# A change to a kernel

A Trainium2 kernel in Tile for eight cores. Each change is traced through the code before it is run; then its result is given, and at the end why.

## The inputs

From the reference program:

~~~python
kernel_name = 'mk_flamingo_gated_d1_seqx_r4_47a221'
~~~

The reference program's inputs, by name, type and shape, before any split over the cores:

~~~text
x: bfloat16 [8, 512, 256]
ctx_1024: bfloat16 [8, 512, 256]
mask_Bx1x1xS2_ff0: bfloat16 [8, 1, 1, 512]
g_xattn: bfloat16 [1]
g_ffn: bfloat16 [1]
L0_xattn_cq_w: bfloat16 [256, 256]
L0_xattn_cq_b: bfloat16 [256]
L0_xattn_ck_w: bfloat16 [256, 256]
L0_xattn_ck_b: bfloat16 [256]
L0_xattn_cv_w: bfloat16 [256, 256]
L0_xattn_cv_b: bfloat16 [256]
L0_xattn_co_w: bfloat16 [256, 256]
L0_xattn_co_b: bfloat16 [256]
L0_xattn_co_g: bfloat16 [256]
L0_xattn_co_be: bfloat16 [256]
L0_xattn_sq_w: bfloat16 [256, 256]
L0_xattn_sq_b: bfloat16 [256]
L0_xattn_sk_w: bfloat16 [256, 256]
L0_xattn_sk_b: bfloat16 [256]
L0_xattn_sv_w: bfloat16 [256, 256]
L0_xattn_sv_b: bfloat16 [256]
L0_xattn_so_w: bfloat16 [256, 256]
L0_xattn_so_b: bfloat16 [256]
L0_xattn_so_g: bfloat16 [256]
L0_xattn_so_be: bfloat16 [256]
L0_xattn_fi_w: bfloat16 [256, 1024]
L0_xattn_fi_b: bfloat16 [1024]
L0_xattn_fo_w: bfloat16 [1024, 256]
L0_xattn_fo_b: bfloat16 [256]
L0_xattn_fo_g: bfloat16 [256]
L0_xattn_fo_be: bfloat16 [256]
L0_ffn_rms_weight: bfloat16 [256]
L0_ffn_gate_w: bfloat16 [8, 256]
L0_ffn_w1: bfloat16 [8, 896, 256]
L0_ffn_w2: bfloat16 [8, 256, 896]
L0_ffn_w3: bfloat16 [8, 896, 256]
~~~

## The kernel

This version passes the check below. Lines that stand in the diff are not repeated here, as marked.

~~~python
from concourse import mybir
import concourse.bass as bass
from concourse.masks import make_identity
BF = mybir.dt.bfloat16
F32 = mybir.dt.float32
A = mybir.ActivationFunctionType
O = mybir.AluOpType
# ... lines 8 to 13 stand in the diff
        "x": (c, None, None),
        "ctx_1024": (c, None, None),
        "mask_Bx1x1xS2_ff0": (c, None, None, None),
    }
def kernel(tc, ins, outs):
    nc = tc.nc
    out = outs[0]
    xin = ins["x"][0]
    ctx = ins["ctx_1024"][0]
    L = lambda n: ins["L0_xattn_" + n]
    M = lambda n: ins["L0_ffn_" + n]
    with (
        tc.sbuf_pool(name="const", bufs=1) as cp,
        tc.sbuf_pool(name="work", bufs=2) as wp,
        tc.psum_pool(name="psum", bufs=1) as pp,
        nc.allow_low_precision(reason="bf16 operands"),
        nc.allow_non_contiguous_dma(reason="small vectors"),
    ):
        def ps_s():
# ... lines 33 to 326 stand in the diff
                    nc.tensor.matmul(s[:, 0:512], lhsT=w1T[:, e, d, i * 128:(i + 1) * 128], rhs=hT[:, d, :], start=(d == 0), stop=(d == 1))
                for d in range(ND):
# ... lines 329 to 341 stand in the diff
        with tc.collective(replica_groups=[list(range(8))], shared_outs=[every], sems=1) as cc:
            (recv,) = cc.sems
            inc = cc.remote_dma_broadcast_einops(every, yN[:], remote_sem=recv, repeat="R p f -> S p R f")
            cc.wait_inc(recv, inc, acquire=[every])
        for r in range(8):
            nc.sync.dma_start(out=out[r].rearrange("(c p) f -> p c f", p=128), in_=every[:, r, :].rearrange("p (c f) -> p c f", f=D))
~~~

## The check

Each version is built for the chip and then run in the instruction-level simulator with its race detector on. The run must end, and the outputs must be finite and agree with the reference within bounds. A version can fail by a data race, a semaphore race, a deadlock, NaN or inf, wrong values, a read of memory that it has not written, or a refusal by the build. The simulator fills memory that was never written with NaN and refuses most reads of bytes that still belong to an earlier tile. Tile gives a tile its slot at its first write; tiles of one tag take their slots in the order in which the code first writes them, while other ready work may be reordered; a deadlock over slots is found when the kernel is built.

## Change 1, to the kernel above

~~~diff
--- before.py
+++ after.py
@@ -8,6 +8,7 @@
 AX = mybir.AxisListType
 T, D, H, DH, F, E, I = 512, 256, 16, 16, 1024, 8, 896
 NT, ND = 4, 2
+HT = 256
 def input_shard_spec():
     c = ("core_a", "core_b", "hbm")
     return {
@@ -33,294 +34,444 @@
             return pp.tile([128, 1024], F32, name="ps_s", tag="s", bufs=2)
         def ps_m(dt=F32):
             return pp.tile([128, 512 if dt == F32 else 1024], dt, name="ps_m", tag="m", bufs=2)
+        def ps_v():
+            return pp.tile([128, 512], F32, name="ps_v", tag="v", bufs=2)
+        W = {}
+        def ptile(shape, dt, name):
+            return wp.tile(shape, dt, name=name, tag="P", bufs=12)
+        def loadw(n, eng):
+            if n in ("cv_w", "sv_w"):
+                W[n] = cp.tile([128, ND, D], BF, name="W" + n)
+            else:
+                W[n] = ptile([128, ND, D], BF, "W" + n)
+            eng.dma_start(out=W[n][:], in_=L(n)[:, :].rearrange("(c p) f -> p c f", p=128))
         xN = cp.tile([128, NT, D], BF, name="xN")
-        nc.sync.dma_start(out=xN[:], in_=xin.rearrange("(c p) f -> p c f", p=128))
-        ctxN = cp.tile([128, NT, D], BF, name="ctxN")
-        nc.scalar.dma_start(out=ctxN[:], in_=ctx.rearrange("(c p) f -> p c f", p=128))
-        W = {}
-        for n in ("cq_w", "ck_w", "cv_w", "sq_w", "sk_w", "sv_w"):
-            W[n] = cp.tile([128, ND, D], BF, name="W" + n)
-            nc.sync.dma_start(out=W[n][:], in_=L(n)[:, :].rearrange("(c p) f -> p c f", p=128))
-        vnames = ["cq_b", "ck_b", "sq_b", "sk_b"]
-        rows = cp.tile([4, D], BF, name="rows")
-        for i, n in enumerate(vnames):
-            nc.scalar.dma_start(out=rows[i:i + 1, :], in_=L(n)[None, :])
-        rows2 = cp.tile([8, D], BF, name="rows2")
+        ctxT = cp.tile([128, ND, T], BF, name="ctxT")
+        nc.sync.dma_start_transpose(out=ctxT[:], in_=ctx[:, :])
+        nc.scalar.dma_start(out=xN[:], in_=xin.rearrange("(c p) f -> p c f", p=128))
+        loadw("ck_w", nc.sync)
+        loadw("cq_w", nc.scalar)
+        rowt = ptile([8, 4, D], BF, "rowt")
+        rows = rowt[0:4, 0, :]
+        rows2 = rowt[0:7, 1, :]
+        gw = rowt[0:8, 2, :]
+        fib = rowt[0:8, 3, 0:128]
+        for i, n in enumerate(["cq_b", "ck_b", "sq_b", "sk_b"]):
+            (nc.sync if i % 2 else nc.scalar).dma_start(out=rows[i:i + 1, :], in_=L(n)[None, :])
+        loadw("cv_w", nc.sync)
+        mk = cp.tile([128, NT], BF, name="mk")
+        nc.gpsimd.dma_start(out=mk[:], in_=ins["mask_Bx1x1xS2_ff0"][0, 0, 0].rearrange("(c p) -> p c", p=128))
         for i, n in enumerate(["co_g", "co_be", "so_g", "so_be", "cv_b", "sv_b"]):
-            nc.scalar.dma_start(out=rows2[i:i + 1, :], in_=L(n)[None, :])
-        nc.scalar.dma_start(out=rows2[6:7, :], in_=M("rms_weight")[None, :])
-        nc.scalar.dma_start(out=rows2[7:8, :], in_=M("rms_weight")[None, :])
-        fib = cp.tile([8, 128], BF, name="fib")
-        nc.scalar.dma_start(out=fib[:], in_=L("fi_b")[:].rearrange("(a b) -> a b", b=128))
-        brow = cp.tile([1, 3, D], BF, name="brow")
+            nc.sync.dma_start(out=rows2[i:i + 1, :], in_=L(n)[None, :])
+        nc.sync.dma_start(out=rows2[6:7, :], in_=M("rms_weight")[None, :])
+        for n in ("sq_w", "sk_w", "sv_w"):
+            loadw(n, nc.sync)
+        brow = ptile([1, 3, D], BF, "brow")
         for i, n in enumerate(["co_b", "so_b", "fo_b"]):
-            nc.scalar.dma_start(out=brow[:, i, :], in_=L(n)[None, :])
-        mk = cp.tile([128, NT], BF, name="mk")
-        nc.scalar.dma_start(out=mk[:], in_=ins["mask_Bx1x1xS2_ff0"][0, 0, 0].rearrange("(c p) -> p c", p=128))
-        gcol = cp.tile([128, 2], BF, name="gcol")
-        nc.scalar.dma_start(out=gcol[:, 0:1], in_=ins["g_xattn"][None, :].to_broadcast([128, 1]))
-        nc.scalar.dma_start(out=gcol[:, 1:2], in_=ins["g_ffn"][None, :].to_broadcast([128, 1]))
-        fog = cp.tile([128, 2, D], BF, name="fog")
-        nc.scalar.dma_start(out=fog[:, 0, :], in_=L("fo_g")[None, :].to_broadcast([128, D]))
-        nc.scalar.dma_start(out=fog[:, 1, :], in_=L("fo_be")[None, :].to_broadcast([128, D]))
+            nc.gpsimd.dma_start(out=brow[:, i, :], in_=L(n)[None, :])
         Wo = {}
+        Wf = {}
         for n in ("co_w", "so_w"):
             Wo[n] = cp.tile([128, 4, D], BF, name="W" + n)
-            nc.gpsimd.memset(Wo[n][:], 0.0)
+            nc.vector.memset(Wo[n][:], 0.0)
             for j in range(4):
                 nc.sync.dma_start(
                     out=Wo[n][32 * j:32 * j + 16, :, :],
                     in_=L(n)[:, :].rearrange("(g j r) n -> j r g n", g=4, j=4)[j])
+            Wf[n] = ptile([128, ND, D], BF, "Wf" + n)
+            nc.sync.dma_start(out=Wf[n][:], in_=L(n)[:, :].rearrange("(c p) f -> p c f", p=128))
+        bct = cp.tile([128, 2, D], BF, name="bct")
+        bcs = ptile([128, 4, D], BF, "bcs")
+        BC = {}
+        for n, t in (("co_g", bct[:, 0, :]), ("so_g", bct[:, 1, :]), ("co_be", bcs[:, 0, :]), ("so_be", bcs[:, 1, :]), ("fo_g", bcs[:, 2, :]), ("fo_be", bcs[:, 3, :])):
+            nc.gpsimd.dma_start(out=t, in_=L(n)[None, :].to_broadcast([128, D]))
+            BC[n] = t
+        gcol = cp.tile([128, 2], BF, name="gcol")
+        nc.gpsimd.dma_start(out=gcol[:, 0:1], in_=ins["g_xattn"][None, :].to_broadcast([128, 1]))
+        nc.gpsimd.dma_start(out=gcol[:, 1:2], in_=ins["g_ffn"][None, :].to_broadcast([128, 1]))
+        nc.sync.dma_start(out=fib, in_=L("fi_b")[:].rearrange("(a b) -> a b", b=128))
+        nc.sync.dma_start(out=gw, in_=M("gate_w")[:, :])
         Wfi = cp.tile([128, ND, F], BF, name="Wfi")
         nc.sync.dma_start(out=Wfi[:], in_=L("fi_w")[:, :].rearrange("(c p) f -> p c f", p=128))
         Wfo = cp.tile([128, 8, D], BF, name="Wfo")
         nc.sync.dma_start(out=Wfo[:], in_=L("fo_w")[:, :].rearrange("(c p) f -> p c f", p=128))
-        gw = cp.tile([8, D], BF, name="gw")
-        nc.sync.dma_start(out=gw[:], in_=M("gate_w")[:, :])
         w1T = cp.tile([128, E, ND, I], BF, name="w1T")
         w3T = cp.tile([128, E, ND, I], BF, name="w3T")
         w2T = cp.tile([128, E, 7, D], BF, name="w2T")
         for e in range(E):
-            for h in range(ND):
-                nc.sync.dma_start_transpose(out=w1T[:, e, h, :], in_=M("w1")[e][:, h * 128:(h + 1) * 128])
-                nc.sync.dma_start_transpose(out=w3T[:, e, h, :], in_=M("w3")[e][:, h * 128:(h + 1) * 128])
-            for c in range(7):
-                nc.sync.dma_start_transpose(out=w2T[:, e, c, :], in_=M("w2")[e][:, c * 128:(c + 1) * 128])
+            nc.sync.dma_start_transpose(out=w1T[:, e, :, :], in_=M("w1")[e])
+            nc.sync.dma_start_transpose(out=w3T[:, e, :, :], in_=M("w3")[e])
+            nc.sync.dma_start_transpose(out=w2T[:, e, :, :], in_=M("w2")[e])
         idf = cp.tile([128, 128], F32, name="idf")
         make_identity(nc, idf[:])
         idb = cp.tile([128, 128], BF, name="idb")
         nc.vector.tensor_copy(idb[:], idf[:])
-        ones_row = cp.tile([1, 128], BF, name="ones_row")
-        nc.vector.memset(ones_row[:], 1.0)
         mhalf = cp.tile([128, NT], F32, name="mhalf")
         nc.vector.memset(mhalf[:], -0.5)
-        def padw(n):
-            t = cp.tile([128, ND, H, 32], BF, name="P" + n)
-            nc.gpsimd.memset(t[:], 0.0)
-            for c in range(ND):
-                nc.vector.tensor_copy(t[:, c, :, 0:16], W[n][:, c, :].rearrange("p (h r) -> p h r", r=16))
-            return t
-        Pw = {n: padw(n) for n in ("cq_w", "ck_w", "sq_w", "sk_w")}
-        prow = cp.tile([4, H, 32], BF, name="prow")
-        nc.vector.memset(prow[:], 0.0)
-        nc.vector.tensor_copy(prow[:, :, 0:16], rows[:].rearrange("p (h r) -> p h r", r=16))
-        qkb = cp.tile([128, 4, 4], F32, name="qkb")
-        tp = ps_m(BF)
-        for g in range(4):
-            nc.tensor.transpose(tp[:, 4 * g:4 * g + 4], prow[:, 4 * g:4 * g + 4, :].rearrange("p h r -> p (h r)"), idb[0:4, 0:4])
-        nc.vector.tensor_copy(qkb[:].rearrange("p g v -> p (g v)"), tp[:, 0:16])
-        vcol = cp.tile([128, ND, 8], F32, name="vcol")
-        vcolb = cp.tile([128, ND, 8], BF, name="vcolb")
-        tp = ps_m(BF)
-        for c in range(ND):
-            nc.tensor.transpose(tp[:, 8 * c:8 * c + 8], rows2[:, c * 128:(c + 1) * 128], idb[0:8, 0:8])
-        for c in range(ND):
-            nc.tensor.transpose(tp[:, 16 + 8 * c:24 + 8 * c], gw[:, c * 128:(c + 1) * 128], idb[0:8, 0:8])
-        nc.tensor.transpose(tp[:, 32:40], fib[:], idb[0:8, 0:8])
-        nc.vector.tensor_copy(vcol[:].rearrange("p c v -> p (c v)"), tp[:, 0:16])
-        nc.vector.tensor_copy(vcolb[:].rearrange("p c v -> p (c v)"), tp[:, 0:16])
-        gwT = cp.tile([128, ND, E], F32, name="gwT")
-        nc.vector.tensor_copy(gwT[:].rearrange("p c v -> p (c v)"), tp[:, 16:32])
-        fibc = cp.tile([128, 8], F32, name="fibc")
-        nc.vector.tensor_copy(fibc[:], tp[:, 32:40])
-        emask = cp.tile([128, NT], F32, name="emask")
-        nc.scalar.activation(emask[:], mk[:], A.Exp)
-        tg = cp.tile([128, 2], F32, name="tg")
-        nc.scalar.activation(tg[:], gcol[:], A.Tanh)
-        foG = cp.tile([128, 2, D], F32, name="foG")
-        nc.vector.tensor_scalar(out=foG[:], in0=fog[:], scalar1=tg[:, 0:1], scalar2=None, op0=O.mult)
-        ob = {}
-        for n, i, v in (("co_w", 0, 4), ("so_w", 1, 5)):
-            Wfull = wp.tile([128, ND, D], BF, name="Wf" + n, tag="Wf")
-            nc.sync.dma_start(out=Wfull[:], in_=L(n)[:, :].rearrange("(c p) f -> p c f", p=128))
-            pb = ps_m()
-            for c in range(ND):
-                nc.tensor.matmul(pb[0:1, 0:D], lhsT=vcolb[:, c, v:v + 1], rhs=Wfull[:, c, :], start=(c == 0), stop=False)
-            nc.tensor.matmul(pb[0:1, 0:D], lhsT=ones_row[0:1, 0:1], rhs=brow[:, i, :], start=False, stop=True)
-            hi = cp.tile([1, D], BF, name="obh" + n)
-            lo = cp.tile([1, D], BF, name="obl" + n)
-            nc.vector.tensor_copy(hi[:], pb[0:1, 0:D])
-            nc.vector.tensor_tensor(out=lo[:], in0=pb[0:1, 0:D], in1=hi[:], op=O.subtract)
-            ob[n] = (hi, lo)
+        onesb = cp.tile([128, 128], BF, name="onesb")
+        nc.vector.memset(onesb[:], 1.0)
         def rstd_of(var_ap, eps, n, name):
-            ve = wp.tile([128, n], F32, name="ve_" + name)
+            r = wp.tile([128, n], F32, name="rs_" + name, bufs=4)
+            ve = wp.tile([128, n], F32, name="ve_" + name, bufs=4)
             nc.gpsimd.tensor_scalar(out=ve[:], in0=var_ap, scalar1=eps, scalar2=None, op0=O.add)
-            r = wp.tile([128, n], F32, name="rs_" + name)
             nc.gpsimd.tensor_tensor(out=r[:], in0=ve[:], in1=mhalf[:, 0:n], op=O.pow)
             return r
         def stats(src, mv, c):
             st = wp.tile([128, 6], F32, name="bst", bufs=4)
             nc.vector.bn_stats(out=st[:], in_=src)
             nc.vector.bn_aggr(out=mv[:, c, :], in_=st[:])
-        def normalize(srcs, dst, eps, name):
-            mv = wp.tile([128, NT, 2], F32, name="mv_" + name)
-            for c in range(NT):
-                stats(srcs[c], mv, c)
-                r = rstd_of(mv[:, c, 1:2], eps, 1, name)
-                nc.vector.tensor_scalar(out=dst[:, c, :], in0=srcs[c], scalar1=mv[:, c, 0:1], scalar2=r[:, 0:1], op0=O.subtract, op1=O.mult)
-            return mv
-        def to_T(srcN, dstT, gi=None):
-            for d in range(ND):
-                tp = ps_m(BF)
-                for c in range(NT):
-                    nc.tensor.transpose(tp[:, c * 128:(c + 1) * 128], srcN[:, c, d * 128:(d + 1) * 128], idb[:])
-                if gi is None:
-                    nc.vector.tensor_copy(dstT[:, d, :], tp[:, 0:512])
+        Pw = {}
+        def padw(n):
+            t = cp.tile([128, ND, H, 32], BF, name="P" + n)
+            nc.gpsimd.memset(t[:, :, :, 16:32].rearrange("p c h r -> p (c h) r"), 0.0)
+            nc.vector.tensor_copy(t[:, :, :, 0:16].rearrange("p c h r -> p (c h) r"), W[n][:].rearrange("p c (h r) -> p (c h) r", r=16))
+            Pw[n] = t
+        xh = ptile([128, NT, D], BF, "xh")
+        xhT = [cp.tile([128, ND, HT], BF, name=f"xhT{h}", tag=f"xT{h}") for h in range(2)]
+        mvx = cp.tile([128, NT, 2], F32, name="mvx")
+        for c in range(NT):
+            stats(xN[:, c, :], mvx, c)
+        rsx = rstd_of(mvx[:, :, 1], 1e-5, NT, "x")
+        for c in range(NT):
+            nc.vector.tensor_scalar(out=xh[:, c, :], in0=xN[:, c, :], scalar1=mvx[:, c, 0:1], scalar2=rsx[:, c:c + 1], op0=O.subtract, op1=O.mult)
+        padw("ck_w")
+        padw("cq_w")
+        for h in range(2):
+            tp = ps_m(BF)
+            for d in range(ND):
+                for c in range(2):
+                    nc.tensor.transpose(tp[:, d * 256 + c * 128:d * 256 + (c + 1) * 128], xh[:, 2 * h + c, d * 128:(d + 1) * 128], idb[:])
+            nc.scalar.copy(xhT[h][:].rearrange("p d t -> p (d t)"), tp[:, 0:512])
+        prow = ptile([4, H, 32], BF, "prow")
+        nc.vector.memset(prow[:], 0.0)
+        nc.vector.tensor_copy(prow[:, :, 0:16], rows.rearrange("p (h r) -> p h r", r=16))
+        qkb = cp.tile([128, 4, 4], F32, name="qkb")
+        tp = ps_m(BF)
+        for g in range(4):
+            nc.tensor.transpose(tp[:, 4 * g:4 * g + 4], prow[:, 4 * g:4 * g + 4, :].rearrange("p h r -> p (h r)"), idb[0:4, 0:4])
+        nc.vector.tensor_copy(qkb[:].rearrange("p g v -> p (g v)"), tp[:, 0:16])
+        def proj_pad(wn, srcT, col, dst, n, g, bi, eng):
+            ps = ps_m()
+            for d in range(ND):
+                nc.tensor.matmul(ps[:, 0:n], lhsT=Pw[wn][:, d, 4 * g:4 * g + 4, :].rearrange("p h r -> p (h r)"), rhs=srcT[:, d, col:col + n], start=(d == 0), stop=(d == 1))
+            if eng is nc.scalar:
+                nc.scalar.activation(dst[:, g, :], ps[:, 0:n], A.Identity, bias=qkb[:, g, bi:bi + 1])
+            else:
+                nc.vector.tensor_scalar(out=dst[:, g, :], in0=ps[:, 0:n], scalar1=qkb[:, g, bi:bi + 1], scalar2=None, op0=O.add)
+        kT1 = [cp.tile([128, 4, HT], BF, name=f"kT1{h}", tag=f"kT1{h}") for h in range(2)]
+        qT1 = [cp.tile([128, 4, HT], BF, name=f"qT1{h}", tag=f"qT1{h}") for h in range(2)]
+        vp1 = [cp.tile([128, 2, H, 32], BF, name=f"vp1{h}", tag=f"vp1{h}") for h in range(2)]
+        vp2 = [cp.tile([128, 2, H, 32], BF, name=f"vp2{h}") for h in range(2)]
+        for t in vp1 + vp2:
+            nc.gpsimd.memset(t[:], 0.0)
+        op1 = cp.tile([128, NT, 32], BF, name="op1")
+        emask = cp.tile([128, NT], F32, name="emask")
+        emb = cp.tile([128, NT], BF, name="emb")
+        nc.scalar.activation(emb[:], mk[:], A.Exp)
+        nc.vector.tensor_copy(emask[:], emb[:])
+        nc.vector.tensor_copy(op1[:], emb[:].to_broadcast([128, NT, 32]))
+        op2 = cp.tile([128, NT, 32], BF, name="op2")
+        nc.gpsimd.memset(op2[:], 1.0)
+        def proj_v(wn, srcT, h, vp, scale):
+            ps = ps_m()
+            for c in range(2):
+                for d in range(ND):
+                    nc.tensor.matmul(ps[:, c * D:(c + 1) * D], lhsT=srcT[:, d, c * 128:(c + 1) * 128], rhs=W[wn][:, d, :], start=(d == 0), stop=(d == 1))
+            if scale is None:
+                nc.vector.tensor_copy(vp[:, :, :, 0:16].rearrange("p c h r -> p (c h) r"), ps[:].rearrange("p (h r) -> p h r", r=16))
+            else:
+                for c in range(2):
+                    nc.vector.tensor_scalar(out=vp[:, c, :, 0:16], in0=ps[:, c * D:(c + 1) * D].rearrange("p (h r) -> p h r", r=16), scalar1=scale[:, 2 * h + c:2 * h + c + 1], scalar2=None, op0=O.mult)
+        for g in range(4):
+            for h in range(2):
+                proj_pad("ck_w", ctxT, h * HT, kT1[h], HT, g, 1, nc.scalar if (h and g < 2) else nc.vector)
+            proj_pad("cq_w", xhT[0], 0, qT1[0], HT, g, 0, nc.scalar if g < 2 else nc.vector)
+            if g == 0:
+                for h in range(2):
+                    ps = ctxT[:, :, h * HT:(h + 1) * HT]
+                    proj_v("cv_w", ps, h, vp1[h], emask)
+        st = {}
+        def bg_const1():
+            vcol = cp.tile([128, ND, 7], F32, name="vcol")
+            vcolb = cp.tile([128, ND, 7], BF, name="vcolb")
+            tp = ps_m(BF)
+            for c in range(ND):
+                nc.tensor.transpose(tp[:, c * 8:c * 8 + 7], rows2[:, c * 128:(c + 1) * 128], idb[0:7, 0:7])
+                nc.tensor.transpose(tp[:, 16 + c * 8:24 + c * 8], gw[:, c * 128:(c + 1) * 128], idb[0:8, 0:8])
+            nc.tensor.transpose(tp[:, 32:40], fib, idb[0:8, 0:8])
+            src = tp[:, 0:16].rearrange("p (c v) -> p c v", v=8)[:, :, 0:7]
+            nc.vector.tensor_copy(vcol[:], src)
+            nc.vector.tensor_copy(vcolb[:], src)
+            fibc = cp.tile([128, 8], F32, name="fibc")
+            nc.vector.tensor_copy(fibc[:], tp[:, 32:40])
+            gwT = cp.tile([128, ND, E], F32, name="gwT")
+            for d in range(ND):
+                nc.vector.tensor_scalar(out=gwT[:, d, :], in0=tp[:, 16 + 8 * d:24 + 8 * d], scalar1=vcol[:, d, 6:7], scalar2=None, op0=O.mult)
+            st.update(vcol=vcol, vcolb=vcolb, fibc=fibc, gwT=gwT)
+        def bg_bias(n, i, v):
+            pb = ps_m()
+            for c in range(ND):
+                lb = wp.tile([128, 128], BF, name="lb")
+                nc.gpsimd.tensor_copy(lb[:], st["vcolb"][:, c, v:v + 1].to_broadcast([128, 128]))
+                nc.tensor.matmul(pb[:, 0:D], lhsT=lb[:], rhs=Wf[n][:, c, :], start=(c == 0), stop=False)
+            nc.tensor.matmul(pb[:, 0:D], lhsT=onesb[0:1, :], rhs=brow[:, i, :], start=False, stop=True)
+            t = cp.tile([128, D], F32, name="bb" + n)
+            nc.vector.tensor_copy(t[:], pb[:, 0:D])
+            return t
+        def bg_bias1():
+            st["bco"] = bg_bias("co_w", 0, 4)
+        def bg_bias2():
+            t = bg_bias("so_w", 1, 5)
+            nc.gpsimd.tensor_tensor(out=t[:], in0=t[:], in1=BC["co_be"], op=O.add)
+            st["bso"] = t
+            pb = ps_m()
+            nc.tensor.matmul(pb[:, 0:D], lhsT=onesb[0:1, :], rhs=brow[:, 2, :], start=True, stop=True)
+            t = cp.tile([128, D], F32, name="bbf")
+            nc.vector.tensor_copy(t[:], pb[:, 0:D])
+            nc.gpsimd.tensor_tensor(out=t[:], in0=t[:], in1=BC["so_be"], op=O.add)
+            st["bfo"] = t
+        tg = cp.tile([128, 2], F32, name="tg")
+        foG = cp.tile([128, 2, D], F32, name="foG")
+        xb = cp.tile([128, NT, D], F32, name="xb")
+        res1 = cp.tile([128, NT, D], F32, name="res1", tag="res1")
+        def bg_gate():
+            nc.scalar.activation(tg[:], gcol[:], A.Tanh)
+            for i in range(2):
+                nc.vector.tensor_scalar(out=foG[:, i, :], in0=bcs[:, 2 + i, :], scalar1=tg[:, 0:1], scalar2=None, op0=O.mult)
+        def bg_xb(c):
+            nc.gpsimd.tensor_tensor(out=xb[:, c, :], in0=xN[:, c, :], in1=foG[:, 1, :], op=O.add)
+        def bg_res1(c):
+            nc.gpsimd.tensor_scalar(out=res1[:, c, :], in0=xN[:, c, :], scalar1=mvx[:, c, 0:1], scalar2=rsx[:, c:c + 1], op0=O.subtract, op1=O.mult)
+            nc.gpsimd.tensor_tensor(out=res1[:, c, :], in0=res1[:, c, :], in1=st["bco"][:], op=O.add)
+        def scores(qT, kT, g, c):
+            s = ps_s()
+            for j in (0, 2, 1, 3):
+                nc.tensor.matmul(s[:, j * HT:(j + 1) * HT], lhsT=kT[c // 2][32 * j:32 * j + 32, g, (c % 2) * 128:(c % 2 + 1) * 128], rhs=qT[32 * j:32 * j + 32, g, :], start=True, stop=True)
+            P = wp.tile([128, 4, HT], BF, name="P", tag="P", bufs=12)
+            nc.scalar.activation(P[:].rearrange("p a b -> p (a b)"), s[:], A.Exp, scale=0.25)
+            return P
+        def pv_chunk(pvs, P, vp, op, g, c):
+            for j in range(4):
+                nc.tensor.matmul(pvs[32 * j:32 * j + 32, 0:HT], lhsT=vp[c // 2][:, c % 2, 4 * g + j, :], rhs=P[:, j, :], start=(c == 0), stop=False, tile_position=(0, 32 * j))
+            for j in range(4):
+                nc.tensor.matmul(pvs[32 * j:32 * j + 32, HT:512], lhsT=op[:, c, :], rhs=P[:, j, :], start=False, stop=(c == 3), tile_position=(0, 32 * j))
+        def pv_norm(pvs, oT, g):
+            rc = wp.tile([128, HT], F32, name="rc")
+            nc.vector.reciprocal(out=rc[:], in_=pvs[:, HT:512])
+            nc.vector.tensor_tensor(out=oT[:, g, :], in0=pvs[:, 0:HT], in1=rc[:], op=O.mult)
+        def oproj(oT, wn, h, res):
+            ps = ps_m()
+            for c in range(2):
+                for g in range(4):
+                    nc.tensor.matmul(ps[:, c * D:(c + 1) * D], lhsT=oT[:, g, c * 128:(c + 1) * 128], rhs=Wo[wn][:, g, :], start=(g == 0), stop=(g == 3))
+            y = wp.tile([128, 2, D], F32, name="y")
+            nc.vector.tensor_tensor(out=y[:].rearrange("p c f -> p (c f)"), in0=ps[:], in1=res[:, 2 * h:2 * h + 2, :].rearrange("p c f -> p (c f)"), op=O.add)
+            return y
+        def ln_half(y, dst, name):
+            mv = wp.tile([128, 2, 2], F32, name="mv" + name)
+            for c in range(2):
+                stats(y[:, c, :], mv, c)
+            r = rstd_of(mv[:, :, 1], 1e-5, 2, name)
+            for c in range(2):
+                nc.vector.tensor_scalar(out=dst[:, c, :], in0=y[:, c, :], scalar1=mv[:, c, 0:1], scalar2=r[:, c:c + 1], op0=O.subtract, op1=O.mult)
+            return mv, r
+        def to_T(n, dst, gi):
+            tp = ps_m(BF)
+            for d in range(ND):
+                for c in range(2):
+                    nc.tensor.transpose(tp[:, d * 256 + c * 128:d * 256 + (c + 1) * 128], n[:, c, d * 128:(d + 1) * 128], idb[:])
+            for d in range(ND):
+                nc.vector.tensor_scalar(out=dst[:, d, :], in0=tp[:, d * 256:(d + 1) * 256], scalar1=st["vcol"][:, d, gi:gi + 1], scalar2=st["vcol"][:, d, gi + 1:gi + 2], op0=O.mult, op1=O.add)
+        oT1 = [cp.tile([128, 4, HT], BF, name=f"oT1{h}") for h in range(2)]
+        oT2 = [cp.tile([128, 4, HT], BF, name=f"oT2{h}", tag=f"qT1{h}") for h in range(2)]
+        x1T = [cp.tile([128, ND, HT], BF, name=f"x1T{h}") for h in range(2)]
+        x2T = [cp.tile([128, ND, HT], BF, name=f"x2T{h}", tag=f"xT{h}") for h in range(2)]
+        res2 = cp.tile([128, NT, D], F32, name="res2")
+        res3 = cp.tile([128, NT, D], F32, name="res3", tag="res1")
+        q2 = [cp.tile([128, 4, HT], BF, name=f"q2{h}", tag=("q20", "vp10")[h]) for h in range(2)]
+        k2 = [cp.tile([128, 4, HT], BF, name=f"k2{h}", tag=("k20", "vp11")[h]) for h in range(2)]
+        def resid(n, h, g, b, dst):
+            for c in range(2):
+                d = dst[:, 2 * h + c, :]
+                nc.gpsimd.tensor_tensor(out=d, in0=n[:, c, :], in1=BC[g], op=O.mult)
+                nc.gpsimd.tensor_tensor(out=d, in0=d, in1=st[b][:], op=O.add)
+        def post1(h):
+            y = oproj(oT1[h], "co_w", h, res1)
+            yield
+            n = wp.tile([128, 2, D], F32, name="n")
+            nb = wp.tile([128, 2, D], BF, name="nb")
+            mv, r = ln_half(y, nb, "a")
+            yield
+            to_T(nb, x1T[h], 0)
+            yield
+            for g in range(4):
+                proj_pad("sk_w", x1T[h], 0, k2[h], HT, g, 3, nc.vector)
+                proj_pad("sq_w", x1T[h], 0, q2[h], HT, g, 2, nc.vector)
+                yield
+                if g == 0:
+                    proj_v("sv_w", x1T[h], h, vp2[h], None)
+                    yield
+            for c in range(2):
+                nc.gpsimd.tensor_scalar(out=n[:, c, :], in0=y[:, c, :], scalar1=mv[:, c, 0:1], scalar2=r[:, c:c + 1], op0=O.subtract, op1=O.mult)
+            resid(n, h, "co_g", "bso", res2)
+            yield
+        x3 = xb
+        hs = cp.tile([128, NT, D], F32, name="hs")
+        hT = cp.tile([128, ND, T], BF, name="hT", tag="kT10")
+        cw = cp.tile([128, NT, E], F32, name="cw")
+        gT = [None, None]
+        def post2a(h):
+            y = oproj(oT2[h], "so_w", h, res2)
+            yield
+            n = wp.tile([128, 2, D], F32, name="n")
+            nb = wp.tile([128, 2, D], BF, name="nb")
+            mv, r = ln_half(y, nb, "b")
+            yield
+            to_T(nb, x2T[h], 2)
+            yield
+            for c in range(2):
+                nc.gpsimd.tensor_scalar(out=n[:, c, :], in0=y[:, c, :], scalar1=mv[:, c, 0:1], scalar2=r[:, c:c + 1], op0=O.subtract, op1=O.mult)
+            resid(n, h, "so_g", "bfo", res3)
+            yield
+        def ffn_up(h):
+            gT[h] = [ptile([128, 4, HT], BF, "gT") for _ in range(2)]
+            for f2 in range(4):
+                ps = ps_m()
+                for i in range(2):
+                    f = 2 * f2 + i
+                    for d in range(ND):
+                        nc.tensor.matmul(ps[:, i * HT:(i + 1) * HT], lhsT=Wfi[:, d, f * 128:(f + 1) * 128], rhs=x2T[h][:, d, :], start=(d == 0), stop=(d == 1))
+                for i in range(2):
+                    f = 2 * f2 + i
+                    nc.scalar.activation(gT[h][f // 4][:, f % 4, :], ps[:, i * HT:(i + 1) * HT], A.Gelu, bias=st["fibc"][:, f:f + 1])
+                yield
+        def ffn_down(h):
+            ps = ps_m()
+            for c in range(2):
+                for f in range(8):
+                    nc.tensor.matmul(ps[:, c * D:(c + 1) * D], lhsT=gT[h][f // 4][:, f % 4, c * 128:(c + 1) * 128], rhs=Wfo[:, f, :], start=(f == 0), stop=(f == 7))
+            y = wp.tile([128, 2, D], F32, name="y")
+            nc.vector.tensor_tensor(out=y[:].rearrange("p c f -> p (c f)"), in0=ps[:], in1=res3[:, 2 * h:2 * h + 2, :].rearrange("p c f -> p (c f)"), op=O.add)
+            n3 = wp.tile([128, 2, D], F32, name="n")
+            ln_half(y, n3, "f")
+            hh = slice(2 * h, 2 * h + 2)
+            for c in range(2):
+                nc.vector.tensor_tensor(out=n3[:, c, :], in0=n3[:, c, :], in1=foG[:, 0, :], op=O.mult)
+            nc.vector.tensor_tensor(out=x3[:, hh, :], in0=n3[:], in1=xb[:, hh, :], op=O.add)
+            mv4, r4 = ln_half(x3[:, hh, :], hs[:, hh, :], "g")
+            ms = wp.tile([128, 2], F32, name="ms")
+            nc.vector.tensor_tensor(out=ms[:], in0=r4[:], in1=r4[:], op=O.mult)
+            nc.vector.tensor_tensor(out=ms[:], in0=ms[:], in1=mv4[:, :, 1], op=O.mult)
+            rr = rstd_of(ms[:], 1e-6, 2, "r")
+            hb = wp.tile([128, 2, D], F32, name="y")
+            for c in range(2):
+                nc.vector.tensor_scalar(out=hb[:, c, :], in0=hs[:, 2 * h + c, :], scalar1=rr[:, c:c + 1], scalar2=None, op0=O.mult)
+            tp = ps_m()
+            for d in range(ND):
+                for c in range(2):
+                    nc.tensor.transpose(tp[:, d * 256 + c * 128:d * 256 + (c + 1) * 128], hb[:, c, d * 128:(d + 1) * 128], idf[:])
+            hTf = wp.tile([128, ND, HT], F32, name="hTf", bufs=1)
+            nc.vector.tensor_copy(hTf[:].rearrange("p d t -> p (d t)"), tp[:])
+            for d in range(ND):
+                nc.vector.tensor_scalar(out=hT[:, d, h * HT:(h + 1) * HT], in0=hTf[:, d, :], scalar1=st["vcol"][:, d, 6:7], scalar2=None, op0=O.mult)
+            lg = ps_m()
+            for c in range(2):
+                for d in range(ND):
+                    nc.tensor.matmul(lg[:, c * E:(c + 1) * E], lhsT=hTf[:, d, c * 128:(c + 1) * 128], rhs=st["gwT"][:, d, :], start=(d == 0), stop=(d == 1))
+            for c in range(2):
+                mx = wp.tile([128, 8], F32, name="mx")
+                lgc = lg[:, c * E:(c + 1) * E]
+                nc.vector.max(out=mx[:], in_=lgc)
+                df = wp.tile([128, 1], F32, name="df")
+                nc.vector.tensor_tensor(out=df[:], in0=mx[:, 0:1], in1=mx[:, 1:2], op=O.subtract)
+                th = wp.tile([128, 1], F32, name="th")
+                nc.scalar.activation(th[:], df[:], A.Tanh, scale=0.5)
+                s1 = wp.tile([128, E], F32, name="s1")
+                s2 = wp.tile([128, E], F32, name="s2")
+                nc.vector.tensor_scalar(out=s1[:], in0=lgc, scalar1=mx[:, 0:1], scalar2=None, op0=O.is_equal)
+                nc.vector.tensor_scalar(out=s2[:], in0=lgc, scalar1=mx[:, 1:2], scalar2=None, op0=O.is_equal)
+                a = wp.tile([128, E], F32, name="ca")
+                nc.vector.tensor_tensor(out=a[:], in0=s1[:], in1=s2[:], op=O.subtract)
+                nc.vector.tensor_tensor(out=s1[:], in0=s1[:], in1=s2[:], op=O.add)
+                nc.vector.scalar_tensor_tensor(out=a[:], in0=a[:], scalar=th[:, 0:1], in1=s1[:], op0=O.mult, op1=O.add)
+                nc.vector.tensor_scalar(out=cw[:, 2 * h + c, :], in0=a[:], scalar1=0.5, scalar2=None, op0=O.mult)
+        def drain(g):
+            for _ in g:
+                pass
+        def run_bg(bg):
+            if bg:
+                b = bg[0]
+                if callable(b):
+                    b()
+                    bg.pop(0)
                 else:
-                    nc.vector.tensor_scalar(out=dstT[:, d, :], in0=tp[:, 0:512], scalar1=vcol[:, d, gi:gi + 1], scalar2=vcol[:, d, gi + 1:gi + 2], op0=O.mult, op1=O.add)
-        def proj_pad(wt, srcT, bi, name):
-            dst = cp.tile([128, 4, T], BF, name=name, tag=name[0])
-            for g in range(4):
-                ps = ps_m()
-                for d in range(ND):
-                    nc.tensor.matmul(ps[:], lhsT=wt[:, d, 4 * g:4 * g + 4, :].rearrange("p h r -> p (h r)"), rhs=srcT[:, d, :], start=(d == 0), stop=(d == 1))
-                nc.vector.tensor_scalar(out=dst[:, g, :], in0=ps[:], scalar1=qkb[:, g, bi:bi + 1], scalar2=None, op0=O.add)
-            return dst
-        def proj_v(wt, srcT, vp, op, masked):
-            for c in range(NT):
-                ps = ps_m()
-                for d in range(ND):
-                    nc.tensor.matmul(ps[:, 0:D], lhsT=srcT[:, d, c * 128:(c + 1) * 128], rhs=wt[:, d, :], start=(d == 0), stop=(d == 1))
-                src = ps[:, 0:D].rearrange("p (h r) -> p h r", r=16)
-                if masked:
-                    nc.vector.tensor_scalar(out=vp[:, c, :, 0:16], in0=src, scalar1=emask[:, c:c + 1], scalar2=None, op0=O.mult)
-                    nc.vector.tensor_copy(op[:, c, :], emask[:, c:c + 1].to_broadcast([128, 32]))
-                else:
-                    nc.vector.tensor_copy(vp[:, c, :, 0:16], src)
-        def attention(qT, kT, vp, op, name):
-            oT = cp.tile([128, 4, T], BF, name="oT" + name, tag="oT")
-            for g in range(4):
-                pv = pp.tile([128, T], F32, name="pv", tag="pv")
-                sm = pp.tile([128, T], F32, name="sm", tag="sm")
-                for c in range(NT):
-                    P = wp.tile([128, 4, T], BF, name="P", tag="P", bufs=3)
-                    for p2 in range(2):
-                        s = ps_s()
-                        for jj in range(2):
-                            j = 2 * p2 + jj
-                            nc.tensor.matmul(s[:, jj * 512:(jj + 1) * 512], lhsT=kT[32 * j:32 * j + 32, g, c * 128:(c + 1) * 128], rhs=qT[32 * j:32 * j + 32, g, :], start=True, stop=True)
-                        nc.scalar.activation(P[:, 2 * p2:2 * p2 + 2, :].rearrange("p a b -> p (a b)"), s[:], A.Exp, scale=0.25)
-                    for j in range(4):
-                        nc.tensor.matmul(pv[32 * j:32 * j + 32, :], lhsT=vp[:, c, 4 * g + j, :], rhs=P[:, j, :], start=(c == 0), stop=(c == 3), tile_position=(0, 32 * j))
-                    for j in range(4):
-                        nc.tensor.matmul(sm[32 * j:32 * j + 32, :], lhsT=op[:, c, :], rhs=P[:, j, :], start=(c == 0), stop=(c == 3), tile_position=(0, 32 * j))
-                rc = wp.tile([128, T], F32, name="rc")
-                nc.vector.reciprocal(out=rc[:], in_=sm[:])
-                nc.vector.tensor_tensor(out=oT[:, g, :], in0=pv[:], in1=rc[:], op=O.mult)
-            return oT
-        def oproj_ln(oT, wn, resT, dstN, name):
-            mv = wp.tile([128, NT, 2], F32, name="mvo")
-            for c in range(NT):
-                ps = ps_m()
-                y = ps[:, 0:D]
-                cs = slice(c * 128, (c + 1) * 128)
-                for g in range(4):
-                    nc.tensor.matmul(y, lhsT=oT[:, g, cs], rhs=Wo[wn][:, g, :], start=(g == 0), stop=False)
-                hi, lo = ob[wn]
-                nc.tensor.matmul(y, lhsT=ones_row[:], rhs=hi[:], start=False, stop=False)
-                nc.tensor.matmul(y, lhsT=ones_row[:], rhs=lo[:], start=False, stop=False)
-                for d in range(ND):
-                    nc.tensor.matmul(ps[:, d * 128:(d + 1) * 128], lhsT=resT[:, d, cs], rhs=idb[:], start=False, stop=(d == 1))
-                stats(y, mv, c)
-                r = rstd_of(mv[:, c, 1:2], 1e-5, 1, "o")
-                nc.vector.tensor_scalar(out=dstN[:, c, :], in0=y, scalar1=mv[:, c, 0:1], scalar2=r[:, 0:1], op0=O.subtract, op1=O.mult)
-        vpc = cp.tile([128, NT, H, 32], BF, name="vpc", tag="vpc")
-        vps = cp.tile([128, NT, H, 32], BF, name="vps")
-        opc = cp.tile([128, NT, 32], BF, name="opc")
-        ops = cp.tile([128, NT, 32], BF, name="ops")
-        nc.gpsimd.memset(vpc[:], 0.0)
-        nc.gpsimd.memset(vps[:], 0.0)
-        nc.gpsimd.memset(ops[:], 1.0)
-        ctxT = cp.tile([128, ND, T], BF, name="ctxT", tag="ctxT")
-        to_T(ctxN, ctxT)
-        kT = proj_pad(Pw["ck_w"], ctxT, 1, "kT")
-        xh = cp.tile([128, NT, D], BF, name="xh")
-        normalize([xN[:, c, :] for c in range(NT)], xh, 1e-5, "x")
-        xhT = cp.tile([128, ND, T], BF, name="xhT", tag="xhT")
-        to_T(xh, xhT)
-        qT = proj_pad(Pw["cq_w"], xhT, 0, "qT")
-        proj_v(W["cv_w"], ctxT, vpc, opc, True)
-        oT = attention(qT, kT, vpc, opc, "c")
-        n1 = cp.tile([128, NT, D], BF, name="n1", tag="xh")
-        oproj_ln(oT, "co_w", xhT, n1, "c")
-        x1T = cp.tile([128, ND, T], BF, name="x1T")
-        to_T(n1, x1T, 0)
-        q2 = proj_pad(Pw["sq_w"], x1T, 2, "q2")
-        k2 = proj_pad(Pw["sk_w"], x1T, 3, "k2")
-        proj_v(W["sv_w"], x1T, vps, ops, False)
-        class Rep:
-            def __getitem__(self, i):
-                return ops[:, i[1], :] if isinstance(i, tuple) else ops[:]
-        oT2 = attention(q2, k2, vps, ops, "s")
-        n2 = cp.tile([128, NT, D], BF, name="n2", tag="xh")
-        oproj_ln(oT2, "so_w", x1T, n2, "s")
-        x2T = cp.tile([128, ND, T], BF, name="x2T", tag="ctxT")
-        to_T(n2, x2T, 2)
-        gT = cp.tile([128, 8, T], BF, name="gT", tag="vpc")
-        for f in range(8):
-            ps = ps_m()
-            for d in range(ND):
-                nc.tensor.matmul(ps[:], lhsT=Wfi[:, d, f * 128:(f + 1) * 128], rhs=x2T[:, d, :], start=(d == 0), stop=(d == 1))
-            nc.scalar.activation(gT[:, f, :], ps[:], A.Gelu, bias=fibc[:, f:f + 1])
-        xb = cp.tile([128, NT, D], F32, name="xb")
-        for c in range(NT):
-            nc.gpsimd.tensor_tensor(out=xb[:, c, :], in0=xN[:, c, :], in1=foG[:, 1, :], op=O.add)
-        x3 = cp.tile([128, NT, D], F32, name="x3")
-        hs = cp.tile([128, NT, D], F32, name="hs")
-        pass
-        mv3 = cp.tile([128, NT, 2], F32, name="mv3")
-        mv4 = cp.tile([128, NT, 2], F32, name="mv4")
-        hT = cp.tile([128, ND, T], BF, name="hT", tag="xhT")
-        cw = cp.tile([128, NT, E], F32, name="cw")
-        for c in range(NT):
-            cs = slice(c * 128, (c + 1) * 128)
-            ps = ps_m()
-            y = ps[:, 0:D]
-            for f in range(8):
-                nc.tensor.matmul(y, lhsT=gT[:, f, cs], rhs=Wfo[:, f, :], start=(f == 0), stop=False)
-            nc.tensor.matmul(y, lhsT=ones_row[:], rhs=brow[:, 2, :], start=False, stop=False)
-            for d in range(ND):
-                nc.tensor.matmul(ps[:, d * 128:(d + 1) * 128], lhsT=x2T[:, d, cs], rhs=idb[:], start=False, stop=(d == 1))
-            stats(y, mv3, c)
-            r = rstd_of(mv3[:, c, 1:2], 1e-5, 1, "f")
-            n3 = wp.tile([128, D], F32, name="n3")
-            nc.vector.tensor_scalar(out=n3[:], in0=y, scalar1=mv3[:, c, 0:1], scalar2=r[:, 0:1], op0=O.subtract, op1=O.mult)
-            nc.vector.tensor_tensor(out=n3[:], in0=n3[:], in1=foG[:, 0, :], op=O.mult)
-            nc.vector.tensor_tensor(out=x3[:, c, :], in0=n3[:], in1=xb[:, c, :], op=O.add)
-            stats(x3[:, c, :], mv4, c)
-            r4 = rstd_of(mv4[:, c, 1:2], 1e-5, 1, "g")
-            nc.vector.tensor_scalar(out=hs[:, c, :], in0=x3[:, c, :], scalar1=mv4[:, c, 0:1], scalar2=r4[:, 0:1], op0=O.subtract, op1=O.mult)
-            ms = wp.tile([128, 1], F32, name="ms")
-            nc.vector.tensor_scalar(out=ms[:], in0=mv4[:, c, 1:2], scalar1=r4[:, 0:1], scalar2=r4[:, 0:1], op0=O.mult, op1=O.mult)
-            rr = rstd_of(ms[:], 1e-6, 1, "r")
-            hb = wp.tile([128, D], F32, name="hb")
-            nc.vector.tensor_scalar(out=hb[:], in0=hs[:, c, :], scalar1=rr[:, 0:1], scalar2=None, op0=O.mult)
-            tp = ps_m()
-            for d in range(ND):
-                nc.tensor.transpose(tp[:, d * 128:(d + 1) * 128], hb[:, d * 128:(d + 1) * 128], idf[:])
-            hTf = wp.tile([128, ND, 128], F32, name="hTf")
-            for d in range(ND):
-                nc.vector.tensor_scalar(out=hTf[:, d, :], in0=tp[:, d * 128:(d + 1) * 128], scalar1=vcol[:, d, 6:7], scalar2=None, op0=O.mult)
-                nc.vector.tensor_copy(hT[:, d, cs], hTf[:, d, :])
-            lg = ps_m()
-            for d in range(ND):
-                nc.tensor.matmul(lg[:, 0:E], lhsT=hTf[:, d, :], rhs=gwT[:, d, :], start=(d == 0), stop=(d == 1))
-            mx = wp.tile([128, 8], F32, name="mx")
-            nc.vector.max(out=mx[:], in_=lg[:, 0:E])
-            sh = wp.tile([128, E], F32, name="sh")
-            nc.vector.tensor_scalar(out=sh[:], in0=lg[:, 0:E], scalar1=mx[:, 0:1], scalar2=None, op0=O.subtract)
-            ex = wp.tile([128, E], F32, name="ex")
-            nc.scalar.activation(ex[:], sh[:], A.Exp)
-            sel = wp.tile([128, E], F32, name="sel")
-            nc.vector.tensor_scalar(out=sel[:], in0=lg[:, 0:E], scalar1=mx[:, 1:2], scalar2=None, op0=O.is_ge)
-            nc.vector.tensor_tensor(out=ex[:], in0=ex[:], in1=sel[:], op=O.mult)
-            ssum = wp.tile([128, 1], F32, name="ssum")
-            nc.vector.reduce_sum(out=ssum[:], in_=ex[:], axis=AX.X)
-            nc.vector.reciprocal(out=ssum[:], in_=ssum[:])
-            nc.vector.tensor_scalar(out=cw[:, c, :], in0=ex[:], scalar1=ssum[:, 0:1], scalar2=None, op0=O.mult)
+                    try:
+                        next(b)
+                    except StopIteration:
+                        bg.pop(0)
+        def finish(bg):
+            while bg:
+                run_bg(bg)
+        LAG = 1
+        pend = []
+        def flush_pend(keep):
+            while len(pend) > keep:
+                pend.pop(0)()
+        class Attn:
+            def __init__(self, qT, kT, vp, op, oT):
+                self.a = (qT, kT, vp, op, oT)
+                self.live = {}
+                self.Ps = {}
+            def units(self, units, bg):
+                qT, kT, vp, op, oT = self.a
+                live, Ps = self.live, self.Ps
+                for (h, g, c, do_pv) in units:
+                    Ps[(h, g, c)] = scores(qT[h], kT, g, c)
+                    def go(h=h, g=g, do_pv=do_pv):
+                        for cc in do_pv:
+                            if (h, g) not in live:
+                                live[(h, g)] = ps_v()
+                            pv_chunk(live[(h, g)], Ps.pop((h, g, cc)), vp, op, g, cc)
+                            if cc == 3:
+                                pv_norm(live.pop((h, g)), oT[h], g)
+                    pend.append(go)
+                    flush_pend(LAG)
+                    run_bg(bg)
+        bg = [bg_const1, bg_bias1, bg_gate]
+        bg += [lambda g=g: proj_pad("cq_w", xhT[1], 0, qT1[1], HT, g, 0, nc.vector) for g in range(4)]
+        bg += [lambda c=c: bg_res1(c) for c in range(NT)]
+        bg += [lambda: padw("sk_w"), lambda: padw("sq_w"), bg_bias2]
+        attn1 = Attn(qT1, kT1, vp1, op1, oT1)
+        attn1.units([(0, g, c, [c]) for g in range(4) for c in range(4)], bg)
+        finish(bg)
+        flush_pend(0)
+        bg = [post1(0)] + [lambda c=c: bg_xb(c) for c in range(NT)]
+        attn1.units([(1, g, c, [c]) for g in range(4) for c in range(4)], bg)
+        finish(bg)
+        flush_pend(0)
+        units2 = []
+        for g in range(4):
+            units2 += [(0, g, 2, [0, 1, 2]), (0, g, 3, [3])]
+        attn2 = Attn(q2, k2, vp2, op2, oT2)
+        bg = [post1(1)]
+        attn2.units([(0, g, c, []) for c in range(2) for g in range(4)], bg)
+        finish(bg)
+        attn2.units(units2, [])
+        bg = []
+        attn2.units([(1, 0, 0, [0])], bg)
+        flush_pend(0)
+        bg = [post2a(0)]
+        attn2.units([(1, g, c, [c]) for g in range(4) for c in range(4) if g or c], bg)
+        finish(bg)
+        flush_pend(0)
+        drain(ffn_up(0))
+        drain(post2a(1))
+        ffn_down(0)
+        drain(ffn_up(1))
+        ffn_down(1)
         acc = hs
         for e in range(E):
-            act = wp.tile([128, 7, T], BF, name="act", tag="P", bufs=3)
+            act = [wp.tile([128, 4, HT], BF, name="act", tag="P", bufs=12)[:].rearrange("p a b -> p (a b)")[:, 0:T] for i in range(7)]
             for i in range(7):
                 s = ps_s()
                 for d in range(ND):
@@ -329,13 +480,13 @@
                     nc.tensor.matmul(s[:, 512:1024], lhsT=w3T[:, e, d, i * 128:(i + 1) * 128], rhs=hT[:, d, :], start=(d == 0), stop=(d == 1))
                 sl = wp.tile([128, T], BF, name="sl")
                 nc.scalar.activation(sl[:], s[:, 0:512], A.Silu)
-                nc.vector.tensor_tensor(out=act[:, i, :], in0=s[:, 512:1024], in1=sl[:], op=O.mult)
+                nc.vector.tensor_tensor(out=act[i], in0=s[:, 512:1024], in1=sl[:], op=O.mult)
             for c in range(NT):
                 ps = ps_m()
                 for i in range(7):
-                    nc.tensor.matmul(ps[:, 0:D], lhsT=act[:, i, c * 128:(c + 1) * 128], rhs=w2T[:, e, i, :], start=(i == 0), stop=(i == 6))
+                    nc.tensor.matmul(ps[:, 0:D], lhsT=act[i][:, c * 128:(c + 1) * 128], rhs=w2T[:, e, i, :], start=(i == 0), stop=(i == 6))
                 nc.vector.scalar_tensor_tensor(out=acc[:, c, :], in0=ps[:, 0:D], scalar=cw[:, c, e:e + 1], in1=acc[:, c, :], op0=O.mult, op1=O.add)
-        yN = cp.tile([128, NT * D], BF, name="yN")
+        yN = cp.tile([128, NT * D], BF, name="yN", tag="kT11")
         for c in range(NT):
             nc.vector.scalar_tensor_tensor(out=yN[:, c * D:(c + 1) * D], in0=acc[:, c, :], scalar=tg[:, 1:2], in1=x3[:, c, :], op0=O.mult, op1=O.add)
         every = w1T[:].rearrange("p a b c -> p (a b c)")[:, 0:8192].rearrange("p (r f) -> p r f", r=8)
~~~

### Trace

1. The hunks in order.
 - `HT = 256` is added.
 - `ps_v` adds tag "v" with two slots, and tags "pv" and "sm" go.
 - `ptile` puts weights, rows, biases, `xh`, `prow` and `gT` on work tag "P" with `bufs=12`.
 - `ctxT` comes by one transposing DMA, and w1, w3 and w2 by one per expert each.
 - `padw`, `proj_pad` and `proj_v` now work per half of 256 tokens.
 - Biases become broadcast tiles `bb...`.
 - `scores`, `pv_chunk` and `Attn` replace `attention`, with background work between units.
 - The residuals move from matmuls to `res1`, `res2` and `res3`.
 - Routing uses tanh.
 - `act` becomes seven tiles of tag "P", and `yN` takes tag `kT11`.

2. PSUM space. "s" is 1024 fp32 = 4 KiB, two slots, four banks. "m" is two banks and "v" is two banks. The total is eight of eight, so it fits exactly.

3. SBUF space, in bytes per partition.
 - The const pool starts with w1T, w3T and w2T at 28672 each = 86016.
 - cv/sv 2048, xN 2048, ctxT 2048, Wo 4096, bct 1024, Wfi and Wfo 8192, idf/idb/onesb 1024, Pw 8192, xT 2048 bring it to 116736.
 - kT1, qT1, vp1 and vp2 add 16384; op1/op2 512; bb 3072; foG 2048; xb, res1 and oT1 12288; x1T 2048; res2 4096; q20 and k20 4096; hs 4096. The sum is 165376.
 - The work pool: P 24576, rc 2048, y 4096, n 4096, nb 2048, hTf 2048, sl 2048, lb 512 = 41472.
 - Small tiles at 32-byte padding are about 2976.
 - The total is about 209824 against about 208 KiB. It fits by roughly 3 KiB.

4. Do the "P" slots deadlock? First writes are ck, cq, rowt, sq, sk, brow, two Wf, bcs, xh, prow: eleven tiles. The first score tile takes slot 12. The second needs a release, and `padw("ck_w")` has already read Wck. Even if slots rotate and the fifth score tile must follow Wsq, `padw("sq_w")` depends on no score tile and can be scheduled ahead. `bg_bias2`, the last reader of brow and bcs, uses "m" tiles whose predecessors are constants and projections. In attn2, eight tiles stay live, then (0,0,2) and (0,0,3) make ten, and `Ps.pop` begins to drain them. Twelve slots suffice. Expert 1's later `act` tiles follow expert 0's releases. No cycle appears.

5. Shared tags.
 - `q2[1]` reuses vp10, whose last reader is attn1's half 1; `post1(1)` starts after `flush_pend(0)`.
 - `oT2[0]` reuses qT10 after all half-0 scores of attn1.
 - `res3` reuses res1, last read by `oproj` in `post1(1)`, before `post2a(0)`.
 - `hT` and `yN` reuse kT1, dead by then.
 Releases cover each of these.

6. Accumulation in `pv_chunk`. For c=0 the pv matmul has `start=True` and clears bits for the whole bank on quadrant j. The sum matmul has `start=False` and lands on columns 256..511 with bits clear, so it overwrites. At c=1 to 3 both add. These are column tiles at `(0, 32 * j)` on disjoint quadrants, which the Trainium skill's PSUM page allows in one bank. In `oproj` the second c clears bits only after the first group is complete, so its data stays.

7. Scores, with real banks. The lines are `for j in (0, 2, 1, 3):` and `s[:, j * HT:(j + 1) * HT]` with `lhsT=kT[c // 2][32 * j:32 * j + 32, ...]`. Columns are 0..255 for j=0, 512..767 for j=2, 256..511 for j=1, 768..1023 for j=3. A bank holds 512 fp32, so j=0 and j=1 share bank 0, and j=2 and j=3 share bank 1. Each operand starts at partition 32j with K=32, so these are four different row tiles. All write 128 output partitions, hence all quadrants.

8. Does anything separate j=0 from j=1? Only j=2 stands between them in the queue. The removed lines gave `s[:, jj * 512:(jj + 1) * 512]`, one bank per row tile within each s tile. The Trainium skill's TensorE page says matmuls on distinct row groups run concurrently, starts about 4 ns apart, while 256 columns take over 100 ns. Program-order completion therefore does not stop overlap. Its PSUM page, "Partial Sum Buffer", says different row tiles may not access one bank at the same time, that software must synchronise them, and that the chip raises a collision. Both j=0 and j=1 belong to one `s` tile, and two TensorE writes get queue order only. No line adds a wait. The pair 2 and 3 in bank 1 is the same. This recurs in every unit, from (0,0,0) to the last.

9. Values elsewhere.
 - `vcol` index 6 is the rms weight. `gwT` is multiplied by it and `hTf` no longer is, so the logits match.
 - `a*th + s1` times 0.5 gives (1±tanh(df/2))/2, the two-way softmax.
 - `res2` = n·co_g + co_be + bias, and `res3` likewise with so_g, so_be and fo_b.
 - The seven-wide transposes leave columns 7 and 15 out, and `src` skips them.

10. Operands. GpSimd touches only SBUF in `resid`, `bg_res1` and `lb`. `emb[:].to_broadcast([128, NT, 32])` widens a 2-D view to 3-D, and the three-dimensional transpose outputs `[128, 2, 512]`, `[128, 2, 896]` and `[128, 7, 256]` match blocked columns by size. The Trainium skill does not say how the builder treats either form, so neither is counted as a fault. All transposes issue from sync, one stream.

11. Weighing. Space, slots, tags and arithmetic close. The one open place is step 8: unordered writes by different row tiles into one bank, present on every schedule and met at the first score unit. Whether the detector models two row tiles of one engine is the doubt. The forecast is a PSUM bank conflict, reported as a race; failing that, the version would pass.

Verdict before the run: it fails with a data race (chance of passing: 45 in 100).

### Result

The version failed with a data race.

~~~text
concourse.bass_interp.WorkerRaceCondition: Worker process crashed during simulation: 1 (exit code 1), 2 (exit code 1), 3 (exit code 1), 4 (exit code 1), 5 (exit code 1), 6 (exit code 1), 7 (exit code 1), 8 (exit code 1)
Worker 1 raised bass_rust.PsumBankConflict: PSUM bank conflict (core 0): PE WRITE(ps_s_363) and the earlier PE WRITE(ps_s_363) both use PSUM bank 2, partitions 0-31, and nothing orders them: the earlier instruction is PE instruction #54 and engine PE is only synchronized with PE instructions through #36. PSUM collision: two Tensor Engine matmuls from different row tiles (stationary operands at SBUF partitions 0 and 32, tiling mode 32x128) write the same PSUM bank quadrant (partitions 0-127 and 0-127) without ordering. The PE array runs different row tiles of one tiling mode concurrently; on tr [cut]
Prior Instruction I-364 :  PE Matmult out=[dt.float32@ps_s_363_set:[[1024, 128], [1, 256]]] in=[dt.bfloat16@qT10_262_set:[[1024, 32], [1, 256]], dt.bfloat16@kT10_260_set:[[1024, 32], [1, 128]]] start_tensor_calc=True stop_tensor_calc=True tile_size=(32, 128) tile_position=(0, 0) ldweights=False  layer=timed_kernel
Current Instruction I-366 :  PE Matmult out=[dt.float32@ps_s_363_set+256:[[1024, 128], [1, 256]]] in=[dt.bfloat16@qT10_262_set+32768:[[1024, 32], [1, 256]], dt.bfloat16@kT10_260_set+32768:[[1024, 32], [1, 128]]] start_tensor_calc=True stop_tensor_calc=True tile_size=(32, 128) tile_position=(32, 0) ldweights=False  layer=timed_kernel
Prior Instruction Traceback:
File "kernel.py", line 445, in kernel
attn1.units([(0, g, c, [c]) for g in range(4) for c in range(4)], bg)
File "kernel.py", line 429, in units
Ps[(h, g, c)] = scores(qT[h], kT, g, c)
File "kernel.py", line 249, in scores
nc.tensor.matmul(s[:, j * HT:(j + 1) * HT], lhsT=kT[c // 2][
~~~

## Trying a fix

Steps 7 and 8 found this fault. I-364 is `scores` with j=0 at tile_position (0, 0), and I-366 is j=1 at (32, 0), 256 columns on; both write PSUM bank 2 of `ps_s_363`. The pair j=2, 3 repeats the slip. The message is cut after "on tr".

~~~diff
--- before.py
+++ after.py
@@ -245,9 +245,11 @@
             nc.gpsimd.tensor_tensor(out=res1[:, c, :], in0=res1[:, c, :], in1=st["bco"][:], op=O.add)
         def scores(qT, kT, g, c):
-            s = ps_s()
-            for j in (0, 2, 1, 3):
-                nc.tensor.matmul(s[:, j * HT:(j + 1) * HT], lhsT=kT[c // 2][32 * j:32 * j + 32, g, (c % 2) * 128:(c % 2 + 1) * 128], rhs=qT[32 * j:32 * j + 32, g, :], start=True, stop=True)
             P = wp.tile([128, 4, HT], BF, name="P", tag="P", bufs=12)
-            nc.scalar.activation(P[:].rearrange("p a b -> p (a b)"), s[:], A.Exp, scale=0.25)
+            for p2 in range(2):
+                s = ps_s()
+                for jj in range(2):
+                    j = 2 * p2 + jj
+                    nc.tensor.matmul(s[:, jj * 512:jj * 512 + HT], lhsT=kT[c // 2][32 * j:32 * j + 32, g, (c % 2) * 128:(c % 2 + 1) * 128], rhs=qT[32 * j:32 * j + 32, g, :], start=True, stop=True)
+                nc.scalar.activation(P[:, 2 * p2:2 * p2 + 2, :], s[:].rearrange("p (a b) -> p a b", b=512)[:, :, 0:HT], A.Exp, scale=0.25)
             return P
         def pv_chunk(pvs, P, vp, op, g, c):
~~~

Each row tile now has its own bank within an `s` tile: j=0 and 1 in one tile, j=2 and 3 in the next. A slot's next matmul waits for the `Exp` that read it, which waited for the earlier matmuls. PSUM stays at eight banks, and no "P" tile is added. Each `Exp` reads only the 512 written columns. The risk is a later fault that the stopped run hid, in slot order, bank sharing or values; the trace found none. Chance of passing: 77 in 100.

The patched version passed the check.

The run confirms the cause: with one bank per row tile inside an `s` tile, the race is gone and the outputs agree (the patched version was not run on a chip). It cures the fault without a wait added between row tiles. It gives up half of each `s` tile's columns and the single `Exp` per unit, and the two "s" slots now hold one unit's scores instead of two.

## Why change 1 failed

The rule is in the Trainium skill's PSUM page: different row tiles may not write one bank at the same time, and software has to order them. Before the change, `s[:, jj * 512:(jj + 1) * 512]` protected these lines, with one bank per row tile.

A chip would be harmed too: the PSUM page measured error 1004 for such writes at four or more fp32 columns (this kernel on a chip: not run).

The trace in hindsight. Steps 7 and 8 decided it: the column ranges put two row tiles in one bank, and queue order was not taken for separation. The message confirms the first unit: both operands of I-364 have offset zero, so g=0 and c=0.

Step 1 is wrong in one name: `padw` pads a whole weight and handles no tokens, so only `proj_pad` and `proj_v` work per half; nothing later rests on it.

The result settles step 11's doubt: the detector does model row tiles. Step 4's reordering of `padw` and step 10's two forms rested on the builder. The failing version got through the build, and the patched version, which leaves those lines alone, passed.

To carry over. When a change makes matmuls from different row tiles (K below 128, operands starting at different 32-partition groups) share a PSUM tile, divide each output's column range by 512 fp32. Check that no two different row tiles of one tiling mode fall in one bank and quadrant without a wait or an explicit drain; interleaving their issue order does not separate them.
